# A change to a kernel

A Trainium2 kernel in raw Bass. Each change is traced through the code before it is run; then its result is given, and at the end why.

## The inputs

From the reference program:

~~~python
kernel_name = 'mk_prb_d1_jaxref_r4_5d60d1'
~~~

The reference program's inputs, by name, type and shape:

~~~text
L0_attn_x: float32 [2, 4096, 512]
L0_attn_W_to_kv: float32 [128, 512]
L0_attn_W_compress: float32 [64, 128]
L0_attn_ln_gamma: float32 [64]
L0_attn_ln_beta: float32 [64]
L0_attn_W_q_comp: float32 [64, 64]
L0_attn_W_kv_comp: float32 [128, 64]
L0_attn_W_comp2lat: float32 [128, 64]
L0_attn_W_out_res: float32 [512, 128]
L0_attn_b_out_res: float32 [512]
L0_ffn_router_w: float32 [16, 512]
L0_ffn_gate_w: float32 [16, 512, 256]
L0_ffn_up_w: float32 [16, 512, 256]
L0_ffn_down_w: float32 [16, 256, 512]
L0_ffn_shared_gate_w: float32 [512, 512]
L0_ffn_shared_up_w: float32 [512, 512]
L0_ffn_shared_down_w: float32 [512, 512]
~~~

## The kernel

This version passes the check below. Parts that the changes do not touch are left out, as marked.

~~~python
from contextlib import ExitStack
import math
import numpy as np
import concourse.bass as bass
from concourse import mybir
F32 = mybir.dt.float32
F32R = mybir.dt.float32r
BF16 = mybir.dt.bfloat16
I32 = mybir.dt.int32
ALU = mybir.AluOpType
ACT = mybir.ActivationFunctionType
AX = mybir.AxisListType
P = 128
B, T, D = 2, 4096, 512
N = B * T
E, FE, FS = 16, 256, 512
C = 64
LAT = 128
GT = 4
GROUP = GT * P
NG = N // GROUP
KD = D // P
FC = FS // P
RT = P
AHEAD = 6
NRT = 2 * N // RT + E
TILES = NRT - 1
REGION = 2 * N
LIST = E * REGION + RT
LN_EPS = 1e-5
QB = T // GROUP
BIG = 3.0e38
# ... lines 33 to 39 stand in the diff
    terms = [t for (sh, sl), (mh, ml) in pairs for t in ((sh, mh), (sh, ml), (sl, mh))]
    for i, (w, m) in enumerate(terms):
        mm = pe.matmul(dst, w, m, start=(first and i == 0), stop=(last and i == len(terms) - 1))
    return mm
def after(eng, sem, value):
    if isinstance(value, int) and value <= 0:
        return
    eng.wait_ge(sem, value)
def hold(eng, gate):
    eng.sem_inc(gate, 1)
def build(nc, x, w_kv, w_compT, gamma, beta, w_qk, w_qk_swap, w_vT, w_c2l, w_outT, b_out, routerT,
          gate_w, up_w, down_w, sh_gate, sh_up, sh_down, rope, ident_in, tri_in, route_in, upto_in, token_in, tile_p_in, fold_in, out):
    q_d = nc.dram_tensor("q_scratch", (C, N), F32, kind="Internal").ap()
    k_d = nc.dram_tensor("k_scratch", (C, N), F32, kind="Internal").ap()
    v_d = nc.dram_tensor("v_scratch", (NG, P, GT * C), F32, kind="Internal").ap()
    base_d = nc.dram_tensor("base_scratch", (N, D), F32, kind="Internal").ap()
    ew_d = nc.dram_tensor("expert_parts", (E, P, 2, 2, EH), F32, kind="Internal").ap()
    xn_d = nc.dram_tensor("xn_scratch", (N, D), F32, kind="Internal").ap()
    list_d = nc.dram_tensor("token_list", (LIST, 2), I32, kind="Internal").ap()
    max_d = nc.dram_tensor("row_maxima", (NG * GT, P), F32, kind="Internal").ap()
    parts_d = nc.dram_tensor("expert_rows", (2 * N, D), F32, kind="Internal").ap()
    with ExitStack() as ctx:
        keep = lambda name, shape, dt: ctx.enter_context(nc.sbuf_tensor(name, shape, dt))
        ident = keep("ident", [P, P], F32)
        table = keep("table", [1, 2, NRT], I32)
        upto_tiles = keep("upto_tiles", [1, E], I32)
        ids_all = keep("ids_all", [P, NRT], I32)
        rows_all = keep("rows_all", [P, NRT], I32)
        w_tiles = keep("w_tiles", [P, NRT], F32)
        floor = nc.sbuf_base
        keep("shared_space", [P, 4 * 2 * EH + AHEAD * D], F32)
        def placed(name, shape, dt, words):
            return nc.alloc_sbuf_tensor_at(name, shape, dt, offset=floor + 4 * words)
        w = placed("w", [P, 2, 2, 2, EH], F32R, 0)
        rows = placed("rows", [P, AHEAD, D], F32, 8 * EH)
        sems = lambda name, count: [ctx.enter_context(nc.semaphore(f"{name}{i}")) for i in range(count)]
        rows_in, base_in = sems("rows_in", AHEAD), sems("base_in", 4)
        w_in, st_base, stored = sems("w_in", 2), sems("st_base", 2), sems("rstored", 2)
        prepare(nc, x, w_kv, w_compT, gamma, beta, w_qk, w_qk_swap, w_vT, b_out, routerT, sh_gate, sh_up,
                sh_down, rope, ident_in, tri_in, route_in, upto_in, token_in, tile_p_in, q_d, k_d, v_d, base_d, xn_d, list_d,
                ident, table, upto_tiles, ids_all, rows_all, w_tiles, ew_d, gate_w, up_w, down_w, w, rows, rows_in, w_in, st_base, placed)
# ... lines 81 to 89 left out
        routed(nc, res, ew_d, xn_d, parts_d, ident, table, upto_tiles, ids_all, rows_all, w_tiles, q_d, k_d, v_d, max_d,
               khl, kh1, vhl, mop, queries, masks, w_kv, w_c2l, w_outT, tri_in, w_vT, gamma, beta, fold_in,
               w, rows, rows_in, w_in, stored, st_base, base_d, base, base_in)
        attend(nc, q_d, max_d, base_d, parts_d, out, ident, khl, kh1, vhl, mop, queries, masks, stored, base, base_in, placed)
def prepare(nc, x, w_kv, w_compT, gamma, beta, w_qk, w_qk_swap, w_vT, b_out, routerT, sh_gate, sh_up,
            sh_down, rope, ident_in, tri_in, route_in, upto_in, token_in, tile_p_in, q_d, k_d, v_d, base_d, xn_d, list_d,
            ident, table, upto_tiles, ids_all, rows_all, w_tiles, ew_d, gate_w, up_w, down_w, w, rows, rows_in, w_in, st_base, placed):
    ctx = ExitStack()
    with ctx:
        sb = lambda name, shape, dt=F32: ctx.enter_context(nc.sbuf_tensor(name, shape, dt))
        ps = lambda name: ctx.enter_context(nc.psum_tensor(name, [P, 512], F32))
        sem = lambda name: ctx.enter_context(nc.semaphore(name))
# ... lines 102 to 106 left out
        gam = sb("gam", [P, 1]); bet = sb("bet", [P, 1]); bias = sb("bias", [P, D])
# ... lines 108 to 121 left out
        zeros = value(xT[1][1][:, :, :]).rearrange("p k t -> p (k t)")[:, 0:2 * LIST // P // 3]
# ... lines 123 to 127 left out
        lc = sb("lc", [P, GT, C + E]); cn = sb("cn", [P, GT, 2, C]); lT = sb("lT", [C + E, GROUP])
# ... lines 129 to 137 left out
        vs = [sb(f"vs_{i}", [P, GT, C]) for i in range(2)]
# ... lines 139 to 148 left out
        setup, wc_done, wc_ev = sem("setup"), sem("wc_done"), sem("wc_ev")
# ... lines 150 to 155 left out
        qkv_done, qk_done, v_done, slot_done = sem("qkv_done"), sem("qk_done"), sem("v_done"), sem("slot_done")
# ... lines 157 to 169 left out
        loads = [(ident[:, :], ident_in), (ht[:, :], w_kv), (wcT[:, :], w_compT),
# ... lines 171 to 173 left out
                 *((gam[h:h + C, :], gamma) for h in (0, C)), *((bet[h:h + C, :], beta) for h in (0, C)),
# ... lines 175 to 205 left out
        def _(sp):
# ... lines 207 to 217 left out
            def first():
# ... lines 219 to 226 left out
                sp.wait_ge(setup, 1)
# ... lines 228 to 238 left out
            def store_ew(n, c):
# ... lines 240 to 242 left out
                for a in range(2):
                    sp.dma_start(dst[:, a, c, :], value(ewp[a][:, :])).then_inc(ew_st, 16)
# ... lines 245 to 269 left out
            def store_qkv(n, q):
                sp.wait_ge(qk_done, n + 1)
                sp.wait_ge(v_done, n + 1)
# ... lines 273 to 277 left out
                sp.dma_start(vdst, vs[q][:, :, :].rearrange("p j c -> p (j c)")).then_inc(st_qkv[q], 16)
            def first_expert():
# ... lines 280 to 285 left out
                for a in range(2):
                    for c in range(2):
                        sp.dma_start(value(w[:, 1, a, c, :]), ew_d[0][:, a, c, :]).then_inc(w_in[0], 16)
            run(sp, first, step)
        @block.tensor
        def _(pe):
# ... lines 292 to 306 left out
            def shared_down(s, j, ks=(0, FC)):
# ... lines 308 to 310 left out
                mm = parts(pe, gb[j][:, :], [([a[:, k, j * P:(j + 1) * P] for a in h], [a[:, k, :] for a in wdp])
                                             for k in range(*ks)], first=(ks[0] == 0), last=(ks[1] == FC))
                if ks[1] == FC:
                    mm.then_inc(d_done, 1)
            def turn(n, j):
# ... lines 316 to 321 left out
                for k in range(KD):
                    mm = pe.transpose(tb[1 - j % 2][:, k * P:(k + 1) * P], xn4[:, j, k * P:(k + 1) * P], ident[:, :])
# ... lines 324 to 331 left out
            def logits_back(n):
                pe.wait_ge(lT_ev, n + 1)
                after(pe, qk_done, n)
                for j in range(GT):
                    mm = pe.transpose(nb[:, j * (C + E):(j + 1) * (C + E)], lT[:, j * P:(j + 1) * P], ident[0:C + E, 0:C + E])
                mm.then_inc(lback_done, 1)
            def turn_c(n):
                pe.wait_ge(cn_done, n + 1)
                hold(pe, pe_gate)
                for j in range(GT):
                    mm = pe.transpose(nb[:, j * P:(j + 1) * P], cn[:, j, :, :].rearrange("p a c -> p (a c)"), ident[:, :])
# ... lines 343 to 360 left out
            def turn_tiles():
                pe.wait_ge(idx_done, 1)
                for c in range(2):
                    mm = pe.transpose(lb[0:1, c * HT:(c + 1) * HT], spot[0:HT, 0, c:c + 1], ident[0:HT, 0:HT])
                mm.then_inc(te_done, 1)
            def turn_numbers():
                pe.wait_ge(lf_done, 1)
                for c in range(2):
                    pe.transpose(nb[:, c * HT:(c + 1) * HT], listf[0:HT, c, :], ident[0:HT, 0:HT])
                    mm = pe.transpose(nb[:, NRT + c * HT:NRT + (c + 1) * HT], listed[0:HT, c, :, 1].bitcast(F32), ident[0:HT, 0:HT])
# ... lines 371 to 438 left out
        def _(act):
# ... lines 440 to 460 left out
            def state_high(n):
                act.wait_ge(cT_done, n + 1)
                after(act, qkv_done, n)
                act.activation(chs[:, :], nb[:, :], ACT.Identity, scale=gam[:, 0:1], bias=bet[:, 0:1]).then_inc(ch_hi, 1)
# ... lines 465 to 523 left out
        def _(dve):
# ... lines 525 to 537 left out
            def norm(n, q):
# ... lines 539 to 541 left out
                for j in range(GT):
                    i = dve.tensor_scalar(xn4[:, j, :], x4[q][:, j, :], mvx[:, j, 0:1], rsx[:, j:j + 1],
                                          ALU.subtract, ALU.mult)
# ... lines 545 to 557 left out
            def choose(n):
# ... lines 559 to 561 left out
                for c in range(2):
# ... lines 563 to 574 left out
                    if c == 0:
                        dve.scalar_tensor_tensor(out=rest[:, :, :], in0=oh[:, 0, :, :], scalar=-BIG, in1=lg,
                                                 op0=ALU.mult, op1=ALU.add).then_inc(chain, 1)
                        linked(n, 8)
            def mask_and_gap(n, q):
                after(dve, pos_done, n)
                dve.tensor_tensor(mask[:, :, :], oh[:, 0, :, :], oh[:, 1, :, :], ALU.add).then_inc(mask_done, 1)
                after(dve, w_done, n - 1)
                dve.tensor_tensor(gap[q][:, :], top[:, 1, :], top[:, 0, :], ALU.subtract).then_inc(gap_done, 1)
            def normed(n):
                dve.wait_ge(rsc_done, n + 1)
                for j in range(GT):
                    i = dve.tensor_scalar(cn[:, j, :, :], lc[:, j, 0:C].unsqueeze(1).broadcast_to([P, 2, C]),
                                          mvc[:, j, 0:1], rsc[:, j:j + 1], ALU.subtract, ALU.mult)
                i.then_inc(cn_done, 1)
            def scaled(n):
                dve.wait_ge(ch_hi, n + 1)
                dve.tensor_scalar(chf[:, :], nb[:, :], gam[:, 0:1], bet[:, 0:1], ALU.mult, ALU.add).then_inc(chain, 1)
            def state_low(n):
                linked(n, 14)
                dve.tensor_tensor(chs[C:P, :], chf[C:P, :], value(chs[C:P, :]), ALU.subtract).then_inc(ch_done, 1)
            def slots(n, q):
                dve.wait_ge(pos_done, n + 1)
                dve.tensor_tensor(pb[:, :, :], lb[:, 0:GT * E].rearrange("p (j e) -> p j e", e=E),
                                  carry[:, :].unsqueeze(1).broadcast_to([P, GT, E]), ALU.add).then_inc(chain, 1)
                linked(n, 15)
                dve.tensor_tensor(carry[:, :], lb[:, GT * E:(GT + 1) * E], carry[:, :], ALU.add).then_inc(pos_ev, 1)
                for c in range(2):
                    i = dve.tensor_tensor(pk[:, c, :, :], oh[:, c, :, :], pb[:, :, :], ALU.mult)
                i.then_inc(chain, 1)
                linked(n, 16)
                for c in range(2):
                    i = dve.tensor_reduce(slotf[:, :, c], pk[:, c, :, :], AX.X, ALU.add)
                i.then_inc(chain, 1)
                linked(n, 17)
                after(dve, scattered[q], times(n, q) * 8)
                at = slice(n * GT, (n + 1) * GT) if isinstance(n, int) else bass.ds(n * GT, GT)
                dve.tensor_copy(tok[q][:, :, :, 0], token[:, at, :])
                dve.tensor_copy(slot[q][:, :, :], slotf[:, :, :]).then_inc(slot_done, 1)
            def roped(n, q):
                dve.wait_ge(qkv_done, n + 1)
                dve.wait_ge(cs_in[q], times(n, q) + 16)
                dve.tensor_tensor(t1[:, :], nb[:, :], cs[q][:, 0, :], ALU.mult)
# ... lines 618 to 624 stand in the diff
                t = 4 * s + f
                dve.wait_ge(sg_done, t + 1)
                after(dve, h_done, t)
                dve.tensor_tensor(ht[:, :], gb[2 * (f % 2) + 1][:, :], sg[f % 2][:, :], ALU.mult).then_inc(ht_done, 1)
            def hidden_low(s, f):
                dve.wait_ge(hh_done, 4 * s + f + 1)
                dve.tensor_tensor(h[1][:, f, :], ht[:, :], value(h[0][:, f, :]), ALU.subtract).then_inc(h_done, 1)
            def turned_low(n, q, j):
                if known(n, 1) and j == 0:
                    dve.wait_ge(cleared, 48)
                dve.wait_ge(t_hi, 4 * n + j + 1)
                cols = slice(j * P, (j + 1) * P)
                dve.tensor_tensor(xT[q][1][:, :, cols], tb[1 - j % 2][:, :].rearrange("p (k t) -> p k t", k=KD),
                                  value(xT[q][0][:, :, cols]), ALU.subtract).then_inc(t_ev, 1)
            def expert_low(n, c):
                dve.wait_ge(ew_hi, 2 * n + c + 1)
                dve.tensor_tensor(ewp[1][:, :], ew[:, :], value(ewp[0][:, :]), ALU.subtract).then_inc(ew_lo, 1)
            def added(s, q, j):
                if j == 0:
                    dve.wait_ge(xb_done, s + 1)
                dve.wait_ge(d_done, 4 * s + j + 1)
                dve.tensor_tensor(xb4[q][:, j, :], gb[j][:, :], xb4[q][:, j, :], ALU.add).then_inc(d_ev, 1)
            def first():
                dve.memset(ones[:, :], 1.0)
                dve.memset(zeros, 0.0).then_inc(blank, 1)
                dve.wait_ge(blank, 1)
# ... lines 651 to 658 stand in the diff
                dve.tensor_copy(before[:, :], tri[:, 0, :])
                dve.tensor_copy(carry[:, :], rt[:, GT, :])
                dve.wait_ge(wc_done, 1)
                dve.tensor_copy(wcr[:, :, 0:C], nb[:, 0:KD * C].rearrange("p (k c) -> p k c", k=KD)).then_inc(wc_ev, 1)
                dve.wait_ge(wc_ev, 1)
                dve.tensor_copy(wcrp[0][:, :, :], wcr[:, :, :]).then_inc(wc_ev, 1)
                dve.wait_ge(wc_ev, 2)
                dve.tensor_tensor(wcrp[1][:, :, :], wcr[:, :, :], value(wcrp[0][:, :, :]), ALU.subtract).then_inc(wc_ev, 1)
                dve.wait_ge(wc_ev, 3)
                dve.tensor_copy(wqkp[0][:, :, :], wqk[:, :, :]).then_inc(wqk_ev, 1)
                dve.wait_ge(wqk_ev, 1)
                dve.tensor_tensor(wqkp[1][:, :, :], wqk[:, :, :], value(wqkp[0][:, :, :]), ALU.subtract).then_inc(wqk_ev, 1)
                for j in range(GT):
                    turned_low(0, 0, j)
            def weights_low(i):
                high, low = (wgp, wup, wdp)[i]
                dve.wait_ge(hi_done, i + 1)
                dve.tensor_tensor(low[:, :, :], staged[i], value(high[:, :, :]), ALU.subtract).then_inc(split_done, 1)
            links = [NG * LINKS]
            def link(i):
                links[0] += 1
                i.then_inc(chain, 1)
                dve.wait_ge(chain, links[0])
            def count_tiles():
                dve.wait_ge(xb_done, NG)
                dve.wait_ge(pos_ev, NG)
                link(dve.tensor_tensor(cnt[:, 0, :], carry[:, :], rt[:, GT, :], ALU.subtract))
                link(dve.tensor_scalar(cnt[:, 1, :], cnt[:, 0, :], float(RT - 1), None, ALU.add))
                link(dve.tensor_copy(cnti[:, 0, :], cnt[:, 1, :]))
                link(dve.tensor_scalar(cnti[:, 1, :], cnti[:, 0, :], RT.bit_length() - 1, None, ALU.logical_shift_right))
                link(dve.tensor_scalar(cnt[:, 2, :], cnti[:, 1, :], 1.0, None, ALU.max))
                tiles_b = lambda p, n: cnt[0:p, 2, :].unsqueeze(1).broadcast_to([p, n, E])
                tri_b = x4[1][:, :, :].rearrange("p a b -> p (a b)")[:, 0:E * E].rearrange("p (a b) -> p a b", b=E)
                link(dve.tensor_tensor(tri_b, upto[:, :, :], tiles_b(P, E), ALU.mult))
                link(dve.tensor_reduce(cnt[:, 3, :], tri_b, AX.X, ALU.add))
                link(dve.tensor_tensor(cnt[:, 4, :], cnt[:, 3, :], cnt[:, 2, :], ALU.subtract))
            def find_spots():
                wide = lambda ap: ap.unsqueeze(1).broadcast_to([P, 2, E])
                link(dve.tensor_tensor(half[:, :, :], tile_p[:, :].unsqueeze(2).broadcast_to([P, 2, E]), wide(cnt[:, 3, :]), ALU.is_ge))
                link(dve.tensor_reduce(spot[:, 0, :], half[:, :, :], AX.X, ALU.add))
                link(dve.tensor_tensor(half[:, :, :], half[:, :, :], wide(cnt[:, 2, :]), ALU.mult))
                link(dve.tensor_reduce(spot[:, 1, :], half[:, :, :], AX.X, ALU.add))
                link(dve.tensor_tensor(spot[:, 2, :], tile_p[:, :], spot[:, 1, :], ALU.subtract))
                link(dve.scalar_tensor_tensor(out=spot[:, 3, :], in0=spot[:, 0, :], scalar=float(REGION // RT),
                                              in1=spot[:, 2, :], op0=ALU.mult, op1=ALU.add))
                link(dve.tensor_scalar(spot[:, 1, :], spot[:, 3, :], float(E * REGION // RT), None, ALU.min))
                dve.tensor_copy(spoti[:, :], spot[:, 1, :]).then_inc(idx_done, 1)
            def table_of_tiles():
                dve.wait_ge(te_done, 1)
                link(dve.tensor_scalar(small[:, :], lb[0:1, 0:NRT], float(E - 1), 1.0, ALU.min, ALU.add))
                link(dve.tensor_copy(table[:, 0, :], small[:, :]))
                link(dve.tensor_scalar(table[:, 1, :], table[:, 0, :], 1, None, ALU.bitwise_and))
                link(dve.tensor_scalar(cnt[:, 4, :], cnt[:, 3, :], 1.0, None, ALU.add))
# ... lines 712 to 819 left out
        def _(pool):
            def root(n, per, mv, rs, waited, done):
                pool.wait_ge(waited, n + 1)
                hold(pool, pool_gate)
                pool.tensor_scalar(rs[:, :], mv[:, :, 1], LN_EPS, None, ALU.add).then_inc(root_chain[per], 1)
                pool.wait_ge(root_chain[per], n + 1)
                pool.tensor_tensor(rs[:, :], rs[:, :], powers[:, 0, :], ALU.pow).then_inc(done, 1)
            def biased(s, n, q):
# ... lines 828 to 834 left out
                for j in range(GT):
                    i = pool.tensor_tensor(xb4[q][:, j, :], x4[q][:, j, :], bias[:, :], ALU.add)
                i.then_inc(xb_done, 1)
            def weighted(n, q):
# ... lines 839 to 845 left out
                pool.tensor_scalar(odds[:, 1, :], odds[:, 0, :], 1.0, None, ALU.add).then_inc(odds_chain, 1)
# ... lines 847 to 850 left out
            def first():
                pool.wait_ge(setup, 1)
# ... lines 853 to 892 left out
def routed(nc, res, ew_d, xn_d, parts_d, ident, table, upto_tiles, ids_all, rows_all, w_tiles, q_d, k_d, v_d, max_d,
           khl, kh1, vhl, mop, queries, masks, w_kv, w_c2l, w_outT, tri_in, w_vT, gamma, beta, fold_in,
           w, rows, rows_in, w_in, stored, st_base, base_d, base, base_in):
    with ExitStack() as ctx:
        sb = lambda name, shape, dt=F32: ctx.enter_context(nc.sbuf_tensor(name, shape, dt))
        ps = lambda name: ctx.enter_context(nc.psum_tensor(name, [P, 512], F32))
        sem = lambda name: ctx.enter_context(nc.semaphore(name))
# ... lines 900 to 909 left out
        wc = sb("wc", [LAT, C]); wv = sb("wv3", [C, C]); gam = sb("gam3", [C, 1]); bet = sb("bet3", [C, 1])
        fold = sb("fold", [C, 2, C]); fold2 = sb("fold2", [C, P])
# ... lines 912 to 925 left out
        sum_w, fold_ev, mo_done, mo_ev, bias_ready, blank = (sem(n) for n in ("sum_w", "fold_ev", "mo_done", "mo_ev",
# ... lines 927 to 934 left out
        for n, which in ((n, which) for n in range(NG - 1, 0, -1) for which in range(3, -1, -1)):
# ... lines 936 to 947 left out
        def _(sp):
            def load(e, q, at):
# ... lines 950 to 954 left out
                for a in range(2):
                    for c in range(2):
                        sp.dma_start(value(w[:, 1 - q, a, c, :]), src[:, a, c, :]).then_inc(w_in[q], 16)
# ... lines 958 to 976 left out
        def _(pe):
# ... lines 978 to 988 left out
            def turn(t):
                for k in range(KD):
                    mm = pe.transpose(tb[t % 2][:, k * P:(k + 1) * P], rows[:, t % AHEAD, k * P:(k + 1) * P], ident[:, :])
# ... lines 992 to 1005 left out
            def turn_hidden(t):
                pe.wait_ge(h_done, t + 1)
                after(pe, hT_lo, t)
                for k in range(FK):
                    mm = pe.transpose(hb[:, k * P:(k + 1) * P], h[t % 2][:, k * P:(k + 1) * P], ident[:, :])
# ... lines 1011 to 1029 left out
            def turn_lowest():
                pe.wait_ge(low_done, NG)
                pe.wait_ge(m_red, FIRST_MAX[NG])
                pe.transpose(mb[0][0:NG * GT, 0:P], lowest[:, :], ident[:, :]).then_inc(lowt_done, 1)
            def fold_weights(step):
# ... lines 1035 to 1037 left out
                elif step == 1:
                    pe.wait_ge(fold_ev, 3)
                    pe.wait_ge(mo_ev, 1)
                    mm = pe.matmul(mb[1][0:C, 0:P], wv[:, :], fold[:, :, :].rearrange("c a m -> c (a m)"), start=True, stop=True)
# ... lines 1042 to 1080 left out
        def _(act):
# ... lines 1082 to 1115 left out
            def load_folds():
                act.wait_ge(highs, 4 * NG)
                act.wait_ge(k_low, NG)
                for dst, src in ((wz, w_kv), (wo, w_outT), (wc[:, :], w_c2l), (wv[:, :], w_vT), (gam[:, :], gamma),
                                 (bet[:, :], beta), (fold[:, 0, :], fold_in)):
# ... lines 1121 to 1130 left out
            def load_queries(k):
# ... lines 1132 to 1134 left out
                act.dma_start(value(qlm[k][C:C + 1, :]), max_d.rearrange("(g j) p -> g (j p)", j=GT)[ORDER[k]:ORDER[k] + 1, :]
# ... lines 1136 to 1139 left out
            for t in range(TILES):
# ... lines 1141 to 1165 left out
                if t == LAST_SLOT + 2:
# ... lines 1167 to 1169 left out
                    act.dma_start(max_d[:, :], value(turned_max[:, :])).then_inc(max_st, 16)
            act.wait_ge(q_in, 96)
            act.wait_ge(m_done, FIRST_MAX[NG])
            for k in range(2):
                act.copy(qh[k][:, :], qa[k][:, :]).then_inc(q_split, 1)
            downed(TILES - 1)
        @block.vector
        def _(dve):
            def turned(t):
                dve.wait_ge(t_hi, t + 1)
                dve.tensor_tensor(rT[t % 2][1][:, :, :], tb[t % 2][:, :].rearrange("p (k t) -> p k t", k=KD),
                                  value(rT[t % 2][0][:, :, :]), ALU.subtract).then_inc(t_lo, 1)
            def hidden(t):
                dve.wait_ge(sg_done, t + 1)
                after(dve, hb_done, t - 1)
                dve.tensor_tensor(h[t % 2][:, :], gu[t % 2][:, FE:2 * FE], sg[t % 2][:, :], ALU.mult).then_inc(h_done, 1)
            def hidden_turned(t):
                dve.wait_ge(hT_hi, t + 1)
                dve.tensor_tensor(hT[t % 2][1][:, :, :], hb[:, 0:FE].rearrange("p (k t) -> p k t", k=FK),
                                  value(hT[t % 2][0][:, :, :]), ALU.subtract).then_inc(hT_lo, 1)
            def split_low(n, which):
                q, at = n % 2, slice(n * GROUP, (n + 1) * GROUP)
                if which == 0:
                    dve.wait_ge(highs, 4 * n + 1)
                    dve.tensor_tensor(khl[C:P, at], ka[q][C:P, :], value(khl[C:P, at]), ALU.subtract).then_inc(k_low, 1)
                if which == 3:
                    dve.wait_ge(highs, 4 * n + 4)
                    dve.tensor_tensor(vhl[:, n, :, C:2 * C], va[q][:, :, :], value(vhl[:, n, :, 0:C]),
                                      ALU.subtract).then_inc(v_low, 1)
            def reduce_max(g):
                n, j, c, width = unit(g)
                dve.wait_ge(m_done, g + 1)
                if g == FIRST_MAX[n]:
                    after(dve, low_done, n - 1)
                dve.tensor_reduce(mx[n % 2][:, j, c:c + 1], mb[g % 2][:, 0:width], AX.X, ALU.max).then_inc(m_red, 1)
                if g + 1 == FIRST_MAX[n + 1]:
                    dve.wait_ge(m_red, g + 1)
                    dve.tensor_reduce(lowest[:, GT * n:GT * n + GT], mx[n % 2][:, :, 0:KEY_GROUPS[n]], AX.X, ALU.max,
                                      negate=True).then_inc(low_done, 1)
            def fold_inputs():
                dve.wait_ge(const_in, CONSTS)
# ... lines 1211 to 1219 stand in the diff
            for q in range(2):
                i = dve.memset(value(qlm[q][C:P, :]), 0.0)
            i.then_inc(q_blank, 1)
            turned(0)
            turned(1)
            for t in range(TILES):
                hidden(t)
                if t == 1:
                    dve.tensor_copy(identb[:, :], ident[:, :])
                    dve.wait_ge(tri_done, 16)
                    dve.tensor_copy(future[:, :], tri[:, :]).then_inc(bias_ready, 1)
                if t == 3:
                    split_low(0, 0)
                    split_low(0, 3)
                for g in maxima(t)[:2]:
                    reduce_max(g)
                if t + 2 < TILES:
                    turned(t + 2)
                for g in maxima(t)[2:]:
                    reduce_max(g)
                for n, which in splits[t]:
                    split_low(n, which)
                hidden_turned(t)
                if t == FOLD_LOAD + 2:
                    fold_inputs()
                if t == FOLD + 3:
                    folded_low()
            for k in range(2):
                dve.wait_ge(q_split, k + 1)
                dve.tensor_tensor(qlm[k][0:C, :], qa[k][0:C, :], value(qh[k][0:C, :]), ALU.subtract)
        @block.gpsimd
        def _(pool):
            def gather(t):
                after(pool, t_done, t - AHEAD + 1)
                pool.indirect_dma_start(rows[:, t % AHEAD, :], None, xn_d[:, :],
                                        bass.IndirectOffsetOnAxis(ap=rows_all[:, t:t + 1], axis=0)).then_inc(rows_in[t % AHEAD], 16)
            def scatter(t):
                pool.wait_ge(d_ev, t + 2)
                pool.indirect_dma_start(parts_d[:, :], bass.IndirectOffsetOnAxis(ap=ids_all[:, t:t + 1], axis=0),
                                        res[t % 2][:, :], None, bounds_check=2 * N - 1, oob_is_err=False
                                        ).then_inc(stored[t % 2], 16)
            for t in range(TILES):
                if t > 0:
                    scatter(t - 1)
                if t + AHEAD < TILES:
                    gather(t + AHEAD)
                n, part = divmod(t, 8)
                at = slice(n * GROUP, (n + 1) * GROUP)
                if n < NG and part == 0:
                    pool.memset(value(kh1[C:P, at]), 0.0).then_inc(blank, 1)
                if n < NG and part == 4:
                    pool.wait_ge(blank, 2 * n + 1)
                    pool.memset(value(kh1[C:C + 1, at]), 1.0).then_inc(blank, 1)
            scatter(TILES - 1)
            pool.wait_ge(blank, 2 * NG)
def attend(nc, q_d, max_d, base_d, parts_d, out, ident, khl, kh1, vhl, mop, queries, masks, stored, base, base_in, placed):
    with ExitStack() as ctx:
        sb = lambda name, shape, dt=F32: ctx.enter_context(nc.sbuf_tensor(name, shape, dt))
        ps = lambda name, banks=1: ctx.enter_context(nc.psum_tensor(name, [P, 512 * banks], F32))
        sem = lambda name: ctx.enter_context(nc.semaphore(name))
        NE, NP, NQ, NB = 2, 4, 3, 4
        LAG = 3
        SCALE = C ** -0.5
        qa, qh, qlm = [*queries[0], placed("qa_2", [P, GROUP], F32, 8 * EH + 4 * GROUP)], queries[1], [
            *queries[2], placed("qlm_2", [P, GROUP], F32R, 8 * EH + 5 * GROUP)]
        identb, future = masks
        last = sb("last", [P, 2], F32R)
        ex = [sb(f"ex_{i}", [P, 2 * GROUP]) for i in range(NE)]
        prp = [[placed(f"pr_{i}{c}", [P, 2 * GROUP], F32R, 4 * EH - (4 - 2 * i - a) * 2 * GROUP) for a, c in enumerate("hl")]
               for i in range(2)]
        prp += [[sb(f"pr_{i}{c}", [P, 2 * GROUP], F32R) for c in "hl"] for i in range(2, NP)]
        oT = [[placed(f"oT_{i}{c}", [P, GROUP], F32R, 8 * EH + (2 * i + a) * GROUP) for a, c in enumerate("hl")] for i in range(2)]
        lr = [sb(f"lr_{i}", [P, 2 * GT]) for i in range(2)]
        sc = [ps(f"sc{i}", 2) for i in range(2)]
        ob = [ps("ob0"), ps("ob1")]
        pj = [ps("pj0"), ps("pj1")]
        q_in, one_in, two_in, out_st = [[sem(f"{name}{i}") for i in range(count)] for name, count in
                                                 (("q_in", NQ), ("one_in", NB), ("two_in", NB), ("out_st", NB))]
        blank, ready, q_high, q_low = sem("a_blank"), sem("a_ready"), sem("q_high"), sem("q_low")
        s_done, e_done, pv_done, low_done = sem("s_done"), sem("e_done"), sem("pv_done"), sem("low_done")
        o_hi, o_ev = sem("o_hi"), sem("o_ev")
        l_done, l_ev, p_done, p_ev = sem("al_done"), sem("l_ev"), sem("p_done"), sem("p_ev")
        base_g = base_d.rearrange("(g j p) d -> g p j d", j=GT, p=P)
        parts_g = parts_d.rearrange("(g j p) d -> g p j d", j=GT, p=P)
        out_g = out.rearrange("b t d -> (b t) d").rearrange("(g j p) d -> g p j d", j=GT, p=P)
        rows_of_max = max_d.rearrange("(g j) p -> g (j p)", j=GT)
        def spread(n, lo, hi):
            own = GT * (n % QB)
            wide = [(n, kb, 2) for kb in range(0, own, 2)]
            narrow = [(n, own + d, 1) for d in range(GT)]
            at = lambda rows, late: [(lo + (hi - lo) * (i + late) / len(rows), row) for i, row in enumerate(rows)]
            return at(wide, 0.0) + at(narrow, 0.5) if wide else at(narrow, 0.5)
        steps = []
        for k in range(NG):
            steps += [row for _, row in sorted(spread(ORDER[k], 0.0, 1.0), key=lambda item: item[0])]
        rank = {n: k for k, n in enumerate(ORDER)}
        group_steps = [[i for i, row in enumerate(steps) if row[0] == n] for n in ORDER]
        first, final = [rows[0] for rows in group_steps], [rows[-1] for rows in group_steps]
        finish = {final[k] + LAG: k for k in range(NG)}
        project_at, free = {}, 0
        for k in range(NG):
            for j in range(GT):
                free = max(free, final[k] + LAG + 2)
                project_at[free] = (k, j)
                free += 2 if free < len(steps) else 1
        TAIL = max(project_at) + 1
        split_at = {first[k] - 6: k for k in range(2, NG)}
        def span(i):
            n, kb, count = steps[i]
            off = max(0, kb - GT * (n % QB)) * P
            return slice(off, GROUP * count)
        block = ctx.enter_context(nc.Block())
        @block.sync
        def _(sp):
            def load_queries(k):
                q, at = k % NQ, slice(ORDER[k] * GROUP, (ORDER[k] + 1) * GROUP)
                if k < NQ:
                    sp.wait_ge(blank, 1)
                else:
                    sp.wait_ge(s_done, final[k - NQ] + 1)
                for half in (slice(0, C), slice(C, P)):
                    sp.dma_start(qa[q][half, :], q_d[:, at]).then_inc(q_in[q], 16)
                sp.dma_start(value(qlm[q][C:C + 1, :]), rows_of_max[ORDER[k]:ORDER[k] + 1, :]).then_inc(q_in[q], 16)
            def load_base(k):
# ... lines 1344 to 1355 left out
                if k:
                    store_out(k - 1)
            for j in range(GT):
                sp.wait_ge(p_ev, GT * (NG - 1) + j + 1)
                sp.dma_start(out_g[ORDER[NG - 1]][:, j, :], base[(NG - 1) % NB][:, j, :]).then_inc(out_st[(NG - 1) % NB], 16)
            for b in range(NB):
                sp.wait_ge(out_st[b], 16 * NG // NB + (16 * (GT - 1) if b == (NG - 1) % NB else 0))
        @block.tensor
        def _(pe):
            def scores(i):
                n, kb, count = steps[i]
                k = rank[n]
                if i == first[k] and k >= 2:
                    pe.wait_ge(q_low, k - 1)
                after(pe, e_done, i - 1)
                at, to, own = n // QB * T + kb * P, span(i).start, kb - GT * (n % QB)
                for c in range(count):
                    dst, key = sc[i % 2][:, c * GROUP + to:(c + 1) * GROUP], slice(at + c * P, at + (c + 1) * P)
                    pe.matmul(dst, khl[:, key], qh[k % NQ][:, to:GROUP], start=True, stop=False)
                    mm = pe.matmul(dst, kh1[:, key], qlm[k % NQ][:, to:GROUP], start=False, stop=own < 0)
                if own >= 0:
                    mm = pe.matmul(sc[i % 2][:, to:to + P], future[:, :], identb[:, :], start=False, stop=True)
                mm.then_inc(s_done, 1)
            def outputs(i):
                n, kb, count = steps[i]
                k = rank[n]
                pe.wait_ge(low_done, i + 1)
                if i == first[k]:
                    after(pe, o_ev, k - 1)
                    after(pe, l_ev, k - 1)
                to = span(i).start
                for c in range(count):
                    b, at = n // QB * QB + (kb + c) // GT, slice(c * GROUP + to, (c + 1) * GROUP)
                    for a in range(2):
                        mm = pe.matmul(ob[k % 2][:, to:GROUP], vhl[:, b, (kb + c) % GT, :], prp[i % NP][a][:, at],
                                       start=(i == first[k] and c == 0 and a == 0),
                                       stop=(i == final[k] and c == count - 1 and a == 1))
                mm.then_inc(pv_done, 1)
            def project(k, j):
# ... lines 1395 to 1403 stand in the diff
            pe.wait_ge(ready, 1)
            for i in range(TAIL):
                if i < len(steps):
                    scores(i)
                if LAG <= i < len(steps) + LAG:
                    outputs(i - LAG)
                if i in project_at:
                    project(*project_at[i])
        @block.scalar
        def _(act):
            def queries_high(k):
                q = k % NQ
                act.wait_ge(q_in[q], 48 * ((k - 2) // NQ if q == 2 else (k - NQ) // NQ) + 48)
                if k >= NQ:
                    act.wait_ge(s_done, final[k - NQ] + 1)
                act.copy(qh[q][:, :], qa[q][:, :]).then_inc(q_high, 1)
            def exps(i):
                act.wait_ge(s_done, i + 1)
                after(act, low_done, i - NE + 1)
                after(act, pv_done, i - NP + 1)
                for dst in (ex[i % NE], prp[i % NP][0]):
                    e = act.activation(dst[:, span(i)], sc[i % 2][:, span(i)], ACT.Exp, scale=SCALE)
                e.then_inc(e_done, 1)
            def output_high(k):
                act.wait_ge(pv_done, final[k] + 1)
                after(act, p_done, GT * (k - 1))
                act.copy(oT[k % 2][0][:, :], ob[k % 2][:, :]).then_inc(o_hi, 1)
            for i in range(TAIL):
                if i < len(steps):
                    exps(i)
                if i in split_at:
                    queries_high(split_at[i])
                if i in finish:
                    output_high(finish[i])
        @block.vector
        def _(dve):
            def queries_low(k):
                q = k % NQ
                dve.wait_ge(q_high, k - 1)
                dve.tensor_tensor(qlm[q][0:C, :], qa[q][0:C, :], value(qh[q][0:C, :]), ALU.subtract).then_inc(q_low, 1)
            def make_low(i):
                dve.wait_ge(e_done, i + 1)
                after(dve, pv_done, i - NP + 1)
                dve.tensor_tensor(prp[i % NP][1][:, span(i)], ex[i % NE][:, span(i)], value(prp[i % NP][0][:, span(i)]),
# ... lines 1448 to 1454 stand in the diff
                    dve.reciprocal(lr[k % 2][:, :], ob[k % 2][:, 0:2 * GT]).then_inc(l_ev, 1)
                    dve.wait_ge(l_ev, k + 1)
                    dve.wait_ge(two_in[k % NB], 16 * (k // NB + 1))
                row = base[k % NB][:, j, :]
# ... lines 1459 to 1465 stand in the diff
                    make_low(i)
                if i in split_at:
                    queries_low(split_at[i])
                if i in finish:
                    output_low(finish[i])
                if i in project_at:
                    combine(*project_at[i])
        @block.gpsimd
        def _(pool):
            def add_rows(k, c):
                if c == 0:
                    pool.wait_ge(base_in[k % NB], 16 * (k // NB) + 16)
                else:
                    pool.wait_ge(one_in[k % NB], 16 * (k // NB + 1))
                pool.dma_start(base[k % NB][:, :, :], parts_g[c * NG + ORDER[k]], accum_op=ALU.add
                               ).then_inc((one_in, two_in)[c][k % NB], 16)
            pool.wait_ge(stored[0], 16 * (TILES - TILES // 2))
            pool.wait_ge(stored[1], 16 * (TILES // 2))
            add_rows(0, 0)
            for k in range(NG):
                if k + 1 < NG:
                    add_rows(k + 1, 0)
                add_rows(k, 1)
def rope_tables():
    f = np.float32
    inv = f(1.0) / np.power(f(10000.0), np.arange(0, C, 2, dtype=f) / f(C)).astype(f)
    angle = np.arange(T, dtype=f)[:, None] * inv[None, :]
    cos, sin = np.cos(angle).astype(f), np.sin(angle).astype(f)
    cos = np.concatenate([cos, cos], axis=1).T
    sin = np.concatenate([-sin, sin], axis=1).T
    one = np.stack([np.concatenate([cos, cos]), np.concatenate([sin, sin])], axis=1)
    seq = one.reshape(2 * C, 2, QB, GROUP).transpose(2, 0, 1, 3)
    return np.ascontiguousarray(np.concatenate([seq] * B))
def shape_tables():
    f = np.float32
    i = np.arange(P)
    tri = np.stack([(i[:, None] < i[None, :]).astype(f), np.where(i[None, :] > i[:, None], f(NEG), f(0)).astype(f)])
    rev = np.tile((E - np.arange(E)).astype(f), (P, GT, 1))
    start = np.tile((np.arange(E) * REGION).astype(f), (P, 1, 1))
    upto = (np.arange(E)[None, :] <= np.arange(E)[:, None]).astype(f)
    upto = np.tile(upto, (P, 1, 1))
# ... lines 1507 to 1514 stand in the diff
    from concourse.bass_utils import run_bass_kernel_spmd
    a = {name: np.asarray(v) for name, v in inputs.items()}
    wq, wkv = a["L0_attn_W_q_comp"], a["L0_attn_W_kv_comp"]
    wqT, wkT, wvT = wq.T, wkv[:C].T, wkv[C:].T
    swap = lambda w: np.concatenate([w[:, C // 2:], w[:, :C // 2]], axis=1)
    ident, tri, route, upto, token, tile_p, fold = shape_tables()
    arrays = {
        "x": a["L0_attn_x"].reshape(N, D), "w_kv": a["L0_attn_W_to_kv"], "w_compT": a["L0_attn_W_compress"].T,
        "gamma": a["L0_attn_ln_gamma"][:, None], "beta": a["L0_attn_ln_beta"][:, None],
        "w_qk": np.concatenate([wqT, wkT], axis=1), "w_qk_swap": np.concatenate([swap(wqT), swap(wkT)], axis=1),
        "w_vT": wvT, "w_c2l": a["L0_attn_W_comp2lat"], "w_outT": a["L0_attn_W_out_res"].T, "b_out": a["L0_attn_b_out_res"],
        "routerT": a["L0_ffn_router_w"].T, "gate_w": a["L0_ffn_gate_w"], "up_w": a["L0_ffn_up_w"],
        "down_w": a["L0_ffn_down_w"], "sh_gate": a["L0_ffn_shared_gate_w"], "sh_up": a["L0_ffn_shared_up_w"],
        "sh_down": a["L0_ffn_shared_down_w"], "rope": rope_tables(), "ident_in": ident, "tri_in": tri,
        "route_in": route, "upto_in": upto, "token_in": token, "tile_p_in": tile_p,
        "fold_in": fold,
    }
    arrays = {name: np.ascontiguousarray(v) for name, v in arrays.items()}
    nc = bacc.Bacc("TRN2", target_bir_lowering=False, num_devices=1)
    args = {name: nc.dram_tensor(name, v.shape, mybir.dt.from_np(v.dtype), kind="ExternalInput").ap()
            for name, v in arrays.items()}
    out = nc.dram_tensor("out", (B, T, D), F32, kind="ExternalOutput").ap()
    build(nc, **args, out=out)
    r = run_bass_kernel_spmd(nc, [arrays], core_ids=[0])
    return r.results[0]["out"]
~~~

## The check

Each version is built for the chip and then run in the instruction-level simulator with its race detector on. The run must end, and the outputs must be finite and agree with the reference within bounds. A version can fail by a data race, a semaphore race, a deadlock, NaN or inf, wrong values, a read of memory that it has not written, or a refusal by the build. The simulator fills memory that was never written with NaN and refuses most reads of bytes that still belong to an earlier tile.

## Change 1, to the kernel above

~~~diff
--- before.py
+++ after.py
@@ -33,7 +33,7 @@
 NEG = -1.0e30
 EW = KD * 2 * FE + FE // P * D
 EH = EW // 2
-CA = C + 1
+ONE = C // 2
 def value(ap):
     return ap.bitcast(F32)
 def parts(pe, dst, pairs, first=True, last=True):
@@ -618,7 +618,8 @@
                 dve.tensor_tensor(t2[:, :], tb[0][:, :], cs[q][:, 1, :], ALU.mult).then_inc(rope_done, 1)
                 after(dve, st_qkv[q], times(n, q) * 3)
                 dve.wait_ge(cn_done, n + 1)
-                dve.tensor_copy(vs[q][:, :, 0:C - 1], cn[:, :, 0, 0:C - 1]).then_inc(v_done, 1)
+                dve.tensor_copy(vs[q][:, :, 0:ONE], cn[:, :, 0, 0:ONE])
+                dve.tensor_copy(vs[q][:, :, ONE + 1:C], cn[:, :, 0, ONE + 1:C]).then_inc(v_done, 1)
                 dve.wait_ge(rope_done, n + 1)
                 dve.tensor_tensor(qks[q][:, :], t1[:, :], t2[:, :], ALU.add).then_inc(qk_done, 1)
             def hidden(s, f):
@@ -651,8 +652,8 @@
                 dve.memset(zeros.bitcast(I32).rearrange("p (c o) -> p c o", o=2)[:, :, 0], 2 * N)
                 for i, number in enumerate((-0.5, -1.0, math.e)):
                     dve.memset(powers[:, i, :], number)
-                dve.memset(vs[0][:, :, C - 1:C], 1.0)
-                dve.memset(vs[1][:, :, C - 1:C], 1.0).then_inc(setup, 1)
+                dve.memset(vs[0][:, :, ONE:ONE + 1], 1.0)
+                dve.memset(vs[1][:, :, ONE:ONE + 1], 1.0).then_inc(setup, 1)
                 norm_sums(0, 0)
                 norm(0, 0)
                 dve.wait_ge(consts, CONSTS)
@@ -1211,9 +1212,9 @@
                 dve.tensor_tensor(wz, wz, wo, ALU.add).then_inc(sum_w, 1)
                 dve.tensor_scalar(fold[:, 0, :], fold[:, 0, :], gam[:, 0:1], None, ALU.mult).then_inc(fold_ev, 1)
                 dve.wait_ge(fold_ev, 1)
-                dve.tensor_copy(fold[:, 0, C - 1:C], bet[:, :]).then_inc(fold_ev, 1)
+                dve.tensor_copy(fold[:, 1, :], fold[:, 0, :]).then_inc(fold_ev, 1)
                 dve.wait_ge(fold_ev, 2)
-                dve.tensor_copy(fold[:, 1, :], fold[:, 0, :]).then_inc(fold_ev, 1)
+                dve.tensor_copy(fold[:, 0, ONE:ONE + 1], bet[:, :]).then_inc(fold_ev, 1)
             def folded_low():
                 dve.wait_ge(mo_ev, 3)
                 dve.tensor_tensor(mop[1][:, :], mo2, value(mop[0][:, :]), ALU.subtract).then_inc(mo_ev, 1)
@@ -1395,9 +1396,7 @@
                 if j == 0:
                     pe.wait_ge(o_ev, k + 1)
                     for i in range(GT):
-                        for c in range(2):
-                            mm = pe.matmul(ob[k % 2][:, 2 * i:2 * i + 2], oT[k % 2][c][:, i * P:(i + 1) * P], last[:, :],
-                                           start=(c == 0), stop=(c == 1))
+                        mm = pe.matmul(ob[k % 2][:, 2 * i:2 * i + 2], oT[k % 2][0][:, i * P:(i + 1) * P], last[:, :], start=True, stop=True)
                     mm.then_inc(l_done, 1)
                 after(pe, p_ev, GT * k + j - 1)
                 parts(pe, pj[j % 2][:, :], [([a[:, j * P:(j + 1) * P] for a in oT[k % 2]], [a[:, :] for a in mop])]).then_inc(p_done, 1)
@@ -1448,7 +1447,9 @@
                                   ALU.subtract).then_inc(low_done, 1)
             def output_low(k):
                 dve.wait_ge(o_hi, k + 1)
-                dve.tensor_tensor(oT[k % 2][1][:, :], ob[k % 2][:, :], value(oT[k % 2][0][:, :]), ALU.subtract).then_inc(o_ev, 1)
+                dve.tensor_tensor(oT[k % 2][1][:, :], ob[k % 2][:, :], value(oT[k % 2][0][:, :]), ALU.subtract)
+                dve.tensor_tensor(oT[k % 2][0][C + ONE:C + ONE + 1, :], ob[k % 2][ONE:ONE + 1, :], value(oT[k % 2][0][ONE:ONE + 1, :]),
+                                  ALU.subtract).then_inc(o_ev, 1)
             def combine(k, j):
                 if j == 0:
                     dve.wait_ge(l_done, k + 1)
@@ -1459,7 +1460,9 @@
                 dve.wait_ge(p_done, GT * k + j + 1)
                 dve.scalar_tensor_tensor(out=row, in0=pj[j % 2][:, :], scalar=lr[k % 2][:, 2 * j:2 * j + 1], in1=row,
                                          op0=ALU.mult, op1=ALU.add).then_inc(p_ev, 1)
-            dve.tensor_copy(last[:, :], ident[:, C - 1:C + 1]).then_inc(ready, 1)
+            for i in range(2):
+                one = dve.tensor_tensor(last[:, i:i + 1], ident[:, ONE:ONE + 1], ident[:, C + ONE:C + ONE + 1], ALU.add)
+            one.then_inc(ready, 1)
             dve.memset(value(qlm[2][C:P, :]), 0.0).then_inc(blank, 1)
             for i in range(TAIL):
                 if i < len(steps):
@@ -1507,8 +1510,8 @@
     token = np.arange(2 * N, dtype=np.int32).reshape(2, NG * GT, P).transpose(2, 1, 0)
     tile_p = (np.arange(P)[:, None] + np.array([0, NRT // 2])[None, :]).astype(f)
     fold = np.eye(C, dtype=f)
-    fold[C - 1, :] = -1
-    fold[:, C - 1] = 0
+    fold[ONE, :] = -1
+    fold[:, ONE] = 0
     return np.eye(P, dtype=f), tri, np.concatenate([rev, start], axis=1), upto, token, tile_p, fold
 def kernel(**inputs):
     import concourse.bacc as bacc
~~~

### Trace

1. The diff, hunk by hunk.
 - Constants: `CA` goes and `ONE = C // 2` = 32 arrives.
 - `roped`: `vs[q]` columns 0:32 and 33:64 are copied from `cn`, and `v_done` is on the second copy.
 - `first`: column 32 of both `vs` buffers is set to 1.0.
 - `fold_inputs`: `fold[:, 1, :]` is copied before `bet` goes into `fold[:, 0, 32]`. There are still three `fold_ev` increments.
 - `project`: four `ob` matmuls use `oT[k % 2][0]` only, where eight used high and low.
 - `output_low`: a second VectorE operation writes row 96 of `oT[k % 2][0]`, and `o_ev` moves to it.
 - `last`: built from ident columns 32 and 96.
 - `shape_tables`: index 63 becomes 32 in `fold`.

2. Is `CA` still needed? No printed line uses it. The left-out lines cannot be checked, so no finding rests on it.

3. Is every byte of `vs` written before `store_qkv` sends it? Columns 0..31 and 33..63 come from the two copies, and column 32 from the memsets in `first`. 32 + 31 + 1 = 64. The copies touch disjoint columns. `v_done` still rises once per n, so `sp.wait_ge(v_done, n + 1)` counts correctly. The memsets precede them on the same queue, and `sp.wait_ge(setup, 1)` covers them. Closed.

4. Does `fold` still mean the same? Host: row 32 is -1 and column 32 is 0, so column m holds e_m - e_32, which restores the missing normalized component as minus the sum of the others. Scaling by `gam` is per partition. `fold[:, 1, :]` now copies column 32 as zeros, and afterwards `fold[:, 0, 32]` gets `bet`. The order: the scale raises `fold_ev` to 1 and is waited for; the copy raises it to 2, `dve.wait_ge(fold_ev, 2)`; `bet` raises it to 3. PE waits for 3. The copy's read of `fold[:, 0, 32]` and the later write to it are separated by a wait. Row 32 of the folded product therefore carries beta, and row 96 is zero.

5. Are the denominators right? `vhl` holds high values in columns 0..63 and low ones in 64..127. Column 32 is exactly 1.0, so its low part at column 96 is 0. `ob` row 32 is the sum l and row 96 is 0. The new row 96 of `oT[0]` becomes l minus its rounded high part. `last` has ones at rows 32 and 96 in both columns, so one matmul gives high + low of l. In the projection, row 96 meets a zero row of `mop`, so the extra value adds nothing. `oT[1]` row 32 still supplies the low part for the beta row, provided the first subtraction sees the old data. Values agree.

6. PSUM in `project`: each matmul has `start=True, stop=True` on columns 2i:2i+2, i = 0..3, after `o_ev >= k + 1`. `first_mm` clears bits, not data, as the Trainium skill's PSUM page states, so the four pairs stand. `l_done` rises once. Nothing accumulates across them. Closed.

7. Operand legality in `output_low`: input `ob[k % 2][32:33, :]` is PSUM at partition 32, `oT[0][32:33, :]` is SBUF at partition 32, and the output starts at 96. There is one PSUM and one SBUF tensor input, and all starts are quadrant starts. The output is F32R, four bytes. For `last`, both inputs start at partition 0 and the F32R columns are disjoint; `ready` sits on the last. The Trainium skill's VectorE page warns only of two SBUF inputs in different quadrants; neither has that. Legal.

8. Are the two operations of `output_low` ordered against each other? The first reads `value(oT[k % 2][0][:, :])`, rows 0..127, which includes row 96, columns 0..511. The second writes `oT[k % 2][0][C + ONE:C + ONE + 1, :]`, which is row 96 of the same buffer, same 512 columns. The first no longer carries an increment, and no wait stands between them. For k = 0: `o_hi >= 1` passes, both issue, and only the second raises `o_ev`. The middle trip k = 8 and the last k = NG - 1 are identical. This is a write after a read on one engine with no semaphore.

9. Does the queue alone close it? The Trainium skill's VectorE page calls the next operation's start a start-to-start gap and not a data-visibility fence. It also models an instruction as held when its quadrants differ from the previous one's; here the output moves from quadrant 0 to quadrant 3, so on that model the chip would hold the second operation. That is a model of the chip's timing, and the check uses a race detector that looks for ordering.

10. How does the surrounding kernel treat same-engine write-after-read?
 - In `prepare`, `hidden` has `after(dve, h_done, t)` before writing `ht`. `h_done` is raised by VectorE's own `hidden_low`, which reads `ht`; the ScalarE read of `ht` is already covered by `hh_done`. That wait serves only this hazard.
 - In `routed`, `reduce_max` has `after(dve, low_done, n - 1)` before rewriting `mx[n % 2]`, which VectorE's own reduction into `lowest` read.
 - In `slots`, `linked(n, 15)` stands between the read of `carry` and its overwrite.
 
 These waits show the hazard being ordered by semaphore wherever it is visible. In `output_low` it is not.

11. Remaining: does PE see both writes? It waits for `o_ev >= k + 1`, raised by the later VectorE operation. Does ScalarE overwrite `oT` too early? `output_high(k)` waits for `p_done >= GT * (k - 1)`, so projections of k - 2 are done. `ob` reuse waits for `o_ev` and `l_ev`. Closed.

12. Weighing: the arithmetic, semaphore counts and operands hold. The one open place is row 96 of `oT[k % 2][0]`, read by the first subtraction and written by the second with no wait, met at the first finished group. The forecast is a data race there. The doubt is whether the detector accepts VectorE's queue order for a read followed by a write, in which case the version would pass.

Verdict before the run: it fails with a data race (chance of passing: 38 in 100).

### Result

The version failed with a data race.

~~~text
RaceCondition: Single-core race (core 0)
WRITE(oT_0h_28578) without proper synchronization with prior op READ(oT_0h_28578) which is DVE instruction #1981, but this WRITE is only synchronized with DVE instructions through #1978.
Prior Instruction I-31683 : DVE TensorTensor wait:S[o_hi]>=1 out=[dt.float32r@oT_0l_28579_set:[[512, 128], [1, 512]]] in=[dt.float32@ob0_set:[[512, 128], [1, 512]], dt.float32@oT_0h_28578_set:[[512, 128], [1, 512]]] op=AluOpType.subtract 
Current Instruction I-31684 : DVE TensorTensor out=[dt.float32r@oT_0h_28578_set+49152:[[512, 1], [1, 512]]] in=[dt.float32@ob0_set+16384:[[512, 1], [1, 512]], dt.float32@oT_0h_28578_set+16384:[[512, 1], [1, 512]]] op=AluOpType.subtract  update:S[o_ev]++1
~~~

## Trying a fix

Step 8 found it: in `output_low`, I-31684 writes row 96 of `oT_0h`, offset 49152, while the read by I-31683, DVE #1981, is covered only through #1978. A completion wait must separate them; a semaphore of its own leaves the counts of `o_ev` unchanged.

~~~diff
--- before.py
+++ after.py
@@ -1299,5 +1299,5 @@
         blank, ready, q_high, q_low = sem("a_blank"), sem("a_ready"), sem("q_high"), sem("q_low")
         s_done, e_done, pv_done, low_done = sem("s_done"), sem("e_done"), sem("pv_done"), sem("low_done")
-        o_hi, o_ev = sem("o_hi"), sem("o_ev")
+        o_hi, o_low, o_ev = sem("o_hi"), sem("o_low"), sem("o_ev")
         l_done, l_ev, p_done, p_ev = sem("al_done"), sem("l_ev"), sem("p_done"), sem("p_ev")
         base_g = base_d.rearrange("(g j p) d -> g p j d", j=GT, p=P)
@@ -1448,5 +1448,6 @@
             def output_low(k):
                 dve.wait_ge(o_hi, k + 1)
-                dve.tensor_tensor(oT[k % 2][1][:, :], ob[k % 2][:, :], value(oT[k % 2][0][:, :]), ALU.subtract)
+                dve.tensor_tensor(oT[k % 2][1][:, :], ob[k % 2][:, :], value(oT[k % 2][0][:, :]), ALU.subtract).then_inc(o_low, 1)
+                dve.wait_ge(o_low, k + 1)
                 dve.tensor_tensor(oT[k % 2][0][C + ONE:C + ONE + 1, :], ob[k % 2][ONE:ONE + 1, :], value(oT[k % 2][0][ONE:ONE + 1, :]),
                                   ALU.subtract).then_inc(o_ev, 1)
~~~

The first subtraction raises `o_low` once per group, and the wait for `k + 1` puts its read before the row-96 write. `o_ev` still rises once, after both operations, so every printed wait on it keeps its count. One semaphore is added, and its next increment follows the wait. The remaining risk is a later race or value error that the first fault hid; the printed arithmetic holds, so a pass is expected. Chance of passing: 88 in 100.

The patched version passed the check.

The run confirms that the wait on `o_low` ends the race and that the check met no second fault behind it; the patched version was not run on a chip. The patch cures the fault: it orders the read before the write and leaves every other wait as it was. No hunk of the change was tested alone.

## Why change 1 failed

The rule that the message applies: a write after a read on VectorE needs the read's completion to have been covered by a wait or an explicit drain, and queue order does not count. Before the change VectorE did not write `oT[k % 2][0]` at all. The only subtraction raised `o_ev` itself, and ScalarE's next write to the buffer waited for `p_done`, which lies behind it.

Whether a chip would be harmed is doubtful. An early write could change only row 96 of `oT[k % 2][1]`, and by step 4, which rests partly on left-out lines, that row meets a zero row of `mop`. The stale data that the VectorE page measures between two operations comes from reads after writes, and its held-instruction model, which would hold the second subtraction, is offered as a model.

The trace in hindsight. Step 8 decided it, and step 10 supported it with waits such as `after(dve, h_done, t)`. The proviso in step 5 is misplaced: the second subtraction writes row 96 only, so row 32 of `oT[1]` does not depend on which data the first one sees in row 96. The result settles the doubt in step 12: the detector does not accept VectorE's queue order for a read followed by a write. The patched version, which adds only the `o_low` semaphore, its increment and the wait on it, supports the value and operand reasoning in steps 4 to 7. Step 2 left `CA` open on left-out lines; the build went through. Step 9's hold on the chip stays a model.

To carry over. When a change makes a VectorE operation overwrite bytes that an earlier VectorE operation reads, check that a semaphore wait, direct or through another engine, or an explicit drain before the write covers the completion of the read, since this race detector does not take VectorE's queue order as ordering.
